# Double-buffered normalised rows for the layer-0 and layer-3 node transposes, with the layer-4 staging copy moved from VectorE to ScalarE

A Trainium2 kernel in raw Bass, reviewed for correctness before it was run.

## The reference

~~~python
import numpy as np
import jax
import jax.numpy as jnp
def _softmax(x, axis=-1):
    return jax.nn.softmax(x, axis=axis)
def _gelu(x):
    return jax.nn.gelu(x, approximate=True)
def _silu(x):
    return jax.nn.silu(x)
def _sigmoid(x):
    return jax.nn.sigmoid(x)
def _layernorm(x, axis=-1, eps=1e-05):
    m = jnp.mean(x, axis=axis, keepdims=True)
    v = jnp.var(x, axis=axis, keepdims=True)
    return (x - m) / jnp.sqrt(v + eps)
def _scatter_add(tgt, idx, src, axis=0):
    return tgt.at[idx].add(src)
def _segment_sum(src, seg, n):
    return jax.ops.segment_sum(src, seg, n)
kernel_name = 'mk_gnn_preln_d4_gnn_r8_b3ed9d'
def setup_inputs(seed: int=0):
    np.random.seed(seed)
    _w = jnp.asarray
    def _rec_inputs():
        import jax
        import jax.numpy as jnp
        _gk = jax.random.key(seed)
        x = -0.000202 + 1 * jax.random.normal(jax.random.fold_in(_gk, 1), (6250, 128), jnp.float32)
        _s = jax.random.randint(jax.random.fold_in(_gk, 2), (50000,), 0, 6250, jnp.int32)
        _d = jax.random.randint(jax.random.fold_in(_gk, 3), (50000,), 0, 6250, jnp.int32)
        _loop = jnp.arange(6250, dtype=jnp.int32)
        src = jnp.concatenate([_s, _d, _loop])
        dst = jnp.concatenate([_d, _s, _loop])
        _o = jnp.argsort(dst, stable=True)
        src = src[_o]
        dst = dst[_o]
        edge_attr3_1x20 = jax.random.uniform(jax.random.fold_in(_gk, 12), (106250, 1, 20), jnp.float32, 0.0, 1)
        edge_weight = jax.random.uniform(jax.random.fold_in(_gk, 14), (106250,), jnp.float32, 0.0, 0.999998)
        edge_weight1 = jax.random.uniform(jax.random.fold_in(_gk, 15), (106250, 1), jnp.float32, 0.0, 0.999999)
        return (x, src, dst, edge_attr3_1x20, edge_weight, edge_weight1)
    x, src, dst, edge_attr3_1x20, edge_weight, edge_weight1 = _rec_inputs()
    def _L0_gnn_setup():
        import jax, jax.numpy as jnp
        import numpy as np
        N_ATOMS = 6250
        N_PAIRS = 75000
        D_FEAT = 128
        D_FILT = 128
        N_RBF = 20
        def ssp(x):
            return jax.nn.softplus(x) - jnp.log(2.0).astype(x.dtype)
        key = jax.random.key(seed)
        ks = jax.random.split(key, 12)
        inp = {'x': jax.random.normal(ks[0], (N_ATOMS, D_FEAT), dtype=jnp.float32), 'pairlist': jax.random.randint(ks[1], (2, N_PAIRS), 0, N_ATOMS, dtype=jnp.int64), 'f_ij': jax.random.uniform(ks[2], (N_PAIRS, 1, N_RBF), dtype=jnp.float32), 'f_ij_cutoff': jax.random.uniform(ks[3], (N_PAIRS, 1), dtype=jnp.float32), 'W_in': jax.random.normal(ks[4], (D_FEAT, D_FILT), dtype=jnp.float32) * 0.05, 'W_f1': jax.random.normal(ks[5], (N_RBF, D_FILT), dtype=jnp.float32) * 0.05, 'b_f1': jnp.zeros((D_FILT,), dtype=jnp.float32), 'W_f2': jax.random.normal(ks[6], (D_FILT, D_FILT), dtype=jnp.float32) * 0.05, 'b_f2': jnp.zeros((D_FILT,), dtype=jnp.float32), 'W_o1': jax.random.normal(ks[7], (D_FILT, D_FEAT), dtype=jnp.float32) * 0.05, 'b_o1': jnp.zeros((D_FEAT,), dtype=jnp.float32), 'W_o2': jax.random.normal(ks[8], (D_FEAT, D_FEAT), dtype=jnp.float32) * 0.05, 'b_o2': jnp.zeros((D_FEAT,), dtype=jnp.float32)}
        return inp
    _L0_gnn_all = _L0_gnn_setup()
    _L0_gnn_in = {k: v for k, v in _L0_gnn_all.items() if k in ('W_in', 'W_f1', 'b_f1', 'W_f2', 'b_f2', 'W_o1', 'b_o1', 'W_o2', 'b_o2')}
    del _L0_gnn_all
    def _L1_gnn_setup():
        import jax, jax.numpy as jnp
        import numpy as np
        N_NODES = 6250
        N_EDGES = 100000
        IN_DIM = 128
        OUT_DIM = 128
        NEG_SLOPE = 0.01
        key = jax.random.key(seed)
        k_h, k_src, k_dst, k_w, k_as, k_ad = jax.random.split(key, 6)
        h = jax.random.normal(k_h, (N_NODES, IN_DIM), dtype=jnp.float32)
        src = jax.random.randint(k_src, (N_EDGES,), 0, N_NODES, dtype=jnp.int32)
        dst = jax.random.randint(k_dst, (N_EDGES,), 0, N_NODES, dtype=jnp.int32)
        gain = float(np.sqrt(2.0))
        std_w = gain * np.sqrt(2.0 / (IN_DIM + OUT_DIM))
        W = jax.random.normal(k_w, (IN_DIM, OUT_DIM), dtype=jnp.float32) * std_w
        std_a = gain * np.sqrt(2.0 / (2 * OUT_DIM + 1))
        a_src = jax.random.normal(k_as, (OUT_DIM,), dtype=jnp.float32) * std_a
        a_dst = jax.random.normal(k_ad, (OUT_DIM,), dtype=jnp.float32) * std_a
        return {'h': h, 'src': src, 'dst': dst, 'W': W, 'a_src': a_src, 'a_dst': a_dst}
    _L1_gnn_all = _L1_gnn_setup()
    _L1_gnn_in = {k: v for k, v in _L1_gnn_all.items() if k in ('W', 'a_src', 'a_dst')}
    del _L1_gnn_all
    def _L2_gnn_setup():
        import jax, jax.numpy as jnp
        import numpy as np
        N_NODES = 12500
        N_EDGES = 200000
        IN_FEATS = 128
        N_HIDDEN = 128
        key = jax.random.key(seed)
        k1, k2, k3, k4 = jax.random.split(key, 4)
        features = jax.random.normal(k1, (N_NODES, IN_FEATS), dtype=jnp.float32)
        src = jax.random.randint(k2, (N_EDGES,), 0, N_NODES, dtype=jnp.int32)
        dst = jax.random.randint(k3, (N_EDGES,), 0, N_NODES, dtype=jnp.int32)
        weight = jax.random.normal(k4, (IN_FEATS, N_HIDDEN), dtype=jnp.float32) * (1.0 / np.sqrt(IN_FEATS))
        bias = jnp.zeros((N_HIDDEN,), dtype=jnp.float32)
        return {'features': features, 'src': src, 'dst': dst, 'weight': weight, 'bias': bias}
    _L2_gnn_all = _L2_gnn_setup()
    _L2_gnn_in = {k: v for k, v in _L2_gnn_all.items() if k in ('weight', 'bias')}
    del _L2_gnn_all
    def _L3_gnn_setup():
        import jax, jax.numpy as jnp
        import numpy as np
        N_NODES = 6250
        NM_SCALE = 3
        def gcn_conv(x, src, dst, ew, W, b, n):
            h = x @ W
            deg = jax.ops.segment_sum(ew, dst, num_segments=n)
            dinv = jnp.where(deg > 0, jax.lax.rsqrt(deg), 0.0)
            norm = dinv[src] * ew * dinv[dst]
            out = jax.ops.segment_sum(h[src] * norm[:, None], dst, num_segments=n)
            return out + b
        def prelu(z, slope):
            return jnp.where(z >= 0, z, slope * z)
        key = jax.random.key(seed)
        ks = jax.random.split(key, 8)
        d_in, d_h = (128, 128)
        E = 100000
        x = jax.random.normal(ks[0], (N_NODES, d_in), dtype=jnp.float32)
        edge_index = jax.random.randint(ks[1], (2, E), 0, N_NODES, dtype=jnp.int64)
        edge_weight = jax.random.uniform(ks[2], (E,), dtype=jnp.float32)
        W0 = jax.random.normal(ks[3], (d_in, d_h), dtype=jnp.float32) / np.sqrt(d_in)
        b0 = jnp.zeros((d_h,), dtype=jnp.float32)
        W1 = jax.random.normal(ks[4], (d_h, d_h), dtype=jnp.float32) / np.sqrt(d_h)
        b1 = jnp.zeros((d_h,), dtype=jnp.float32)
        prelu_w = jnp.full((d_h,), 0.25, dtype=jnp.float32)
        mixing = jnp.full((NM_SCALE, 1), 1.0 / NM_SCALE, dtype=jnp.float32)
        return {'x': x, 'edge_index': edge_index, 'edge_weight': edge_weight, 'W0': W0, 'b0': b0, 'W1': W1, 'b1': b1, 'prelu_w': prelu_w, 'mixing': mixing}
    _L3_gnn_all = _L3_gnn_setup()
    _L3_gnn_in = {k: v for k, v in _L3_gnn_all.items() if k in ('W0', 'b0', 'W1', 'b1', 'prelu_w', 'mixing')}
    del _L3_gnn_all
    return {'x': x, 'src': src, 'dst': dst, 'edge_attr3_1x20': edge_attr3_1x20, 'edge_weight': edge_weight, 'edge_weight1': edge_weight1, 'L0_gnn_W_in': _L0_gnn_in['W_in'], 'L0_gnn_W_f1': _L0_gnn_in['W_f1'], 'L0_gnn_b_f1': _L0_gnn_in['b_f1'], 'L0_gnn_W_f2': _L0_gnn_in['W_f2'], 'L0_gnn_b_f2': _L0_gnn_in['b_f2'], 'L0_gnn_W_o1': _L0_gnn_in['W_o1'], 'L0_gnn_b_o1': _L0_gnn_in['b_o1'], 'L0_gnn_W_o2': _L0_gnn_in['W_o2'], 'L0_gnn_b_o2': _L0_gnn_in['b_o2'], 'L1_gnn_W': _L1_gnn_in['W'], 'L1_gnn_a_src': _L1_gnn_in['a_src'], 'L1_gnn_a_dst': _L1_gnn_in['a_dst'], 'L2_gnn_weight': _L2_gnn_in['weight'], 'L2_gnn_bias': _L2_gnn_in['bias'], 'L3_gnn_W0': _L3_gnn_in['W0'], 'L3_gnn_b0': _L3_gnn_in['b0'], 'L3_gnn_W1': _L3_gnn_in['W1'], 'L3_gnn_b1': _L3_gnn_in['b1'], 'L3_gnn_prelu_w': _L3_gnn_in['prelu_w'], 'L3_gnn_mixing': _L3_gnn_in['mixing']}
def reference(x, src, dst, edge_attr3_1x20, edge_weight, edge_weight1, L0_gnn_W_in, L0_gnn_W_f1, L0_gnn_b_f1, L0_gnn_W_f2, L0_gnn_b_f2, L0_gnn_W_o1, L0_gnn_b_o1, L0_gnn_W_o2, L0_gnn_b_o2, L1_gnn_W, L1_gnn_a_src, L1_gnn_a_dst, L2_gnn_weight, L2_gnn_bias, L3_gnn_W0, L3_gnn_b0, L3_gnn_W1, L3_gnn_b1, L3_gnn_prelu_w, L3_gnn_mixing):
    import jax
    import jax.numpy as jnp
    def _L0_gnn_ref(x, pairlist, f_ij, f_ij_cutoff, W_in, W_f1, b_f1, W_f2, b_f2, W_o1, b_o1, W_o2, b_o2):
        import jax, jax.numpy as jnp
        import numpy as np
        N_ATOMS = 6250
        N_PAIRS = 75000
        D_FEAT = 128
        D_FILT = 128
        N_RBF = 20
        def ssp(x):
            return jax.nn.softplus(x) - jnp.log(2.0).astype(x.dtype)
        n_atoms = x.shape[0]
        h = x @ W_in
        Wij = ssp(f_ij[:, 0, :] @ W_f1 + b_f1) @ W_f2 + b_f2
        idx_i = pairlist[0]
        idx_j = pairlist[1]
        x_ij = h[idx_j] * Wij * f_ij_cutoff
        agg = jax.ops.segment_sum(x_ij, idx_i, num_segments=n_atoms)
        out = ssp(agg @ W_o1 + b_o1) @ W_o2 + b_o2
        return out
    def _L1_gnn_ref(h, src, dst, W, a_src, a_dst):
        import jax, jax.numpy as jnp
        import numpy as np
        N_NODES = 6250
        N_EDGES = 100000
        IN_DIM = 128
        OUT_DIM = 128
        NEG_SLOPE = 0.01
        n = h.shape[0]
        z = h @ W
        e = z[src] @ a_src + z[dst] @ a_dst
        e = jnp.where(e >= 0, e, NEG_SLOPE * e)
        m = jax.ops.segment_max(e, dst, num_segments=n)
        m = jnp.where(jnp.isfinite(m), m, 0.0)
        ex = jnp.exp(e - m[dst])
        denom = jax.ops.segment_sum(ex, dst, num_segments=n)
        denom = jnp.where(denom > 0, denom, 1.0)
        alpha = ex / denom[dst]
        out = jax.ops.segment_sum(alpha[:, None] * z[src], dst, num_segments=n)
        return out
    def _L2_gnn_ref(features, src, dst, weight, bias):
        import jax, jax.numpy as jnp
        import numpy as np
        N_NODES = 12500
        N_EDGES = 200000
        IN_FEATS = 128
        N_HIDDEN = 128
        n = features.shape[0]
        ones_e = jnp.ones(src.shape[0], dtype=features.dtype)
        deg_out = jnp.clip(jax.ops.segment_sum(ones_e, src, num_segments=n), 1.0)
        deg_in = jnp.clip(jax.ops.segment_sum(ones_e, dst, num_segments=n), 1.0)
        h = features * jax.lax.rsqrt(deg_out)[:, None]
        agg = jax.ops.segment_sum(h[src], dst, num_segments=n)
        agg = agg * jax.lax.rsqrt(deg_in)[:, None]
        out = agg @ weight + bias
        return jax.nn.relu(out)
    def _L3_gnn_ref(x, edge_index, edge_weight, W0, b0, W1, b1, prelu_w, mixing):
        import jax, jax.numpy as jnp
        import numpy as np
        N_NODES = 6250
        NM_SCALE = 3
        def gcn_conv(x, src, dst, ew, W, b, n):
            h = x @ W
            deg = jax.ops.segment_sum(ew, dst, num_segments=n)
            dinv = jnp.where(deg > 0, jax.lax.rsqrt(deg), 0.0)
            norm = dinv[src] * ew * dinv[dst]
            out = jax.ops.segment_sum(h[src] * norm[:, None], dst, num_segments=n)
            return out + b
        def prelu(z, slope):
            return jnp.where(z >= 0, z, slope * z)
        n = x.shape[0]
        loop = jnp.arange(n, dtype=edge_index.dtype)
        src = jnp.concatenate([edge_index[0], loop])
        dst = jnp.concatenate([edge_index[1], loop])
        ew = jnp.concatenate([edge_weight, jnp.ones((n,), dtype=edge_weight.dtype)])
        def features(z):
            z = prelu(gcn_conv(z, src, dst, ew, W0, b0, n), prelu_w)
            z = prelu(gcn_conv(z, src, dst, ew, W1, b1, n), prelu_w)
            return z
        feats_T = jnp.stack([features(x) for _ in range(NM_SCALE)])
        coeff = jax.nn.softmax(mixing, axis=0).squeeze(-1)
        return jnp.einsum('tnj,t->nj', feats_T, coeff)
    edge_index = jnp.stack([src, dst])
    h = jnp.maximum(_layernorm(x, axis=-1), 0.0)
    x = x + _L0_gnn_ref(h, edge_index, edge_attr3_1x20, edge_weight1, L0_gnn_W_in, L0_gnn_W_f1, L0_gnn_b_f1, L0_gnn_W_f2, L0_gnn_b_f2, L0_gnn_W_o1, L0_gnn_b_o1, L0_gnn_W_o2, L0_gnn_b_o2)
    h = jnp.maximum(_layernorm(x, axis=-1), 0.0)
    x = x + _L1_gnn_ref(h, src, dst, L1_gnn_W, L1_gnn_a_src, L1_gnn_a_dst)
    h = jnp.maximum(_layernorm(x, axis=-1), 0.0)
    x = x + _L2_gnn_ref(h, src, dst, L2_gnn_weight, L2_gnn_bias)
    h = jnp.maximum(_layernorm(x, axis=-1), 0.0)
    x = x + _L3_gnn_ref(h, edge_index, edge_weight, L3_gnn_W0, L3_gnn_b0, L3_gnn_W1, L3_gnn_b1, L3_gnn_prelu_w, L3_gnn_mixing)
    return x
_drawn_inputs = setup_inputs
def setup_inputs(seed=0):
    import zlib
    import numpy as np
    out = dict(_drawn_inputs(seed))
    spreads = {'L0_gnn_b_f1': (0.0, 0.8),
     'L0_gnn_b_f2': (0.0, 0.376),
     'L0_gnn_b_o1': (0.0, 2.0),
     'L0_gnn_b_o2': (0.0, 0.8),
     'L2_gnn_bias': (0.0, 0.8),
     'L3_gnn_b0': (0.0, 0.8),
     'L3_gnn_b1': (0.0, 0.8),
     'L3_gnn_prelu_w': (0.25, 0.6),
     'L3_gnn_mixing': (0.3333333432674408, 0.6)}
    factors = {'edge_attr3_1x20': 8.0,
     'edge_weight': 101.779,
     'edge_weight1': 7.336,
     'L0_gnn_W_f1': 3.969,
     'L0_gnn_W_f2': 3.333,
     'L1_gnn_a_src': 25.388,
     'L1_gnn_a_dst': 37.439,
     'L3_gnn_W0': 2.866,
     'L3_gnn_W1': 2.917}
    for name, (base, spread) in spreads.items():
        noise = np.random.default_rng([zlib.crc32(name.encode()), seed]).standard_normal(out[name].shape)
        drawn = base * np.exp(spread * noise) if base else spread * noise
        out[name] = jnp.asarray(drawn.astype(out[name].dtype))
    for name, factor in factors.items():
        out[name] = (out[name] * factor).astype(out[name].dtype)
    return out
~~~

## The kernel before

This version passed the check below.

Parts that the change does not touch are left out, as marked.

~~~python
from contextlib import ExitStack
import numpy as np
import concourse.bass as bass
from concourse import mybir
F32 = mybir.dt.float32
BF16 = mybir.dt.bfloat16
I32 = mybir.dt.int32
ALU = mybir.AluOpType
ACT = mybir.ActivationFunctionType
AX = mybir.AxisListType
P = 128
D = 128
TILES = 8
CHUNK = P * TILES
ROWS = 4
SUMS = 4
NODES_PER_BATCH = 7
EPS = 1e-5
NO_NODE = -1
SLOPE_GAT = 0.01
F16 = mybir.dt.float16
SLOTS = 12
GROUP = 4
TURN = 2 * GROUP
# ... lines 25 to 43 left out
class Mix:
# ... lines 45 to 55 left out
    def applied(self, group):
        return group + self.index * (self.chunks // GROUP)
    def rows(self, use):
        return use * (16 * self.thin) + 16 * (self.rows0 * (self.chunks // ROWS))
    def indices(self, use):
# ... lines 61 to 64 left out
def build_program(nc, a, out):
    N, _ = a["x"].shape
    E_COLS = a["src"].shape[1]
    CHUNKS = E_COLS // TILES
    BLOCKS = -(-N // P)
    FULL = N // P
    REST = N - FULL * P
    NPAD = BLOCKS * P
    RBF = a["attr"].shape[0]
    RB1 = RBF + 1
    NJ = BLOCKS // NODES_PER_BATCH
    BJ = NODES_PER_BATCH
    BW = BJ * P
    HALF = BW // 2
    TW = D + 4
    ONE, ZS, ZD = D, D + 1, D + 2
    LOW = 64
    ACC = NPAD + P
    MIX = a["mixing"].shape[1]
    HIS = BLOCKS + BLOCKS % 2
    KEYS = HIS * SLOTS
    SEG = GROUP * SLOTS
    PLANE = HIS * SEG
    GROUPS = CHUNKS // GROUP
    STORED = 2
# ... lines 90 to 93 left out
    tables = [nc.dram_tensor(f"table_{n}", [NPAD if n > 1 else ACC, TW if n == 1 else D], F32, kind="Internal").ap()
              for n in range(5)]
    adjacency = nc.dram_tensor("adjacency", [GROUPS, P, STORED * PLANE], F32, kind="Internal").ap()
    sums_dram = [nc.dram_tensor(f"sums_{q}", [ACC, TW], F32, kind="Internal").ap() for q in range(SUMS)]
    with ExitStack() as ctx:
        def sb(name, cols, dt=F32, rows=P):
            return ctx.enter_context(nc.sbuf_tensor(name, [rows, cols], dt))
        def pb(name, cols, dt=F32):
            return ctx.enter_context(nc.psum_tensor(name, [P, cols], dt))
        def sem(name):
            return ctx.enter_context(nc.semaphore(name))
        def sems(prefix, names):
            return {n: sem(f"{prefix}_{n}") for n in names.split()}
        X = sb("X", BLOCKS * D)
# ... lines 108 to 112 left out
        G = [sb(f"G{r}", TILES * TW) for r in range(ROWS)]
# ... lines 114 to 122 left out
        S = [sb(f"S{k}", CHUNK) for k in range(2)]
# ... lines 124 to 137 left out
        W = {n: early[:, q * D:(q + 1) * D] for q, n in enumerate(("in", "f2", "o1", "o2"))}
# ... lines 139 to 169 left out
        SW = BJ * TW
        sums_at = [[G[q][:, 0:SW] for q in range(SUMS)], [top[:, (1 + q) * CHUNK:(1 + q) * CHUNK + SW] for q in range(SUMS)]]
        dst_row = [top[:, (2 + r) * CHUNK:(3 + r) * CHUNK].bitcast(I32) for r in range(ROWS)]
        src_row = [acc[:, r * CHUNK:(r + 1) * CHUNK].bitcast(I32) for r in range(ROWS)]
        same = [stage[:, k * CHUNK:(k + 1) * CHUNK] for k in range(2)]
        earlier = stage[:, 2 * CHUNK:3 * CHUNK]
        src_i = top[:, 0:E_COLS].bitcast(I32)
        h_win = [early[:, (9 + r) * D:(10 + r) * D] for r in range(ROWS)]
# ... lines 178 to 186 left out
        gather_f = sb("gather_f", TILES)
        dup = {n: sb(f"dup_{n}", TILES) for n in ("count", "is", "away", "to")}
        tri = sb("tri", P)
        pidx = sb("pidx", 1)
        pidx_i = sb("pidx_i", 1, I32)
        trash = sb("trash", 1)
        bf2_part = [sb(f"bf2_part{k}", D, BF16) for k in range(3)]
        bf2_rows = sb("bf2_rows", D, BF16)
        ones16 = sb("ones16", P, BF16)
        far = [G[q][:, 0:E_COLS] for q in range(4)]
        parts_i = G[0][:, 0:E_COLS].bitcast(I32)
        score = sb("score", 2 * BJ)
        deg = sb("deg", 2 * BLOCKS)
        degroot = sb("degroot", 2 * BLOCKS)
        dinv = sb("dinv", 2 * BLOCKS)
        positive = sb("positive", BLOCKS)
        ZERO = ACC // P * TW // 12
        zeros = rest[:, 0:ZERO]
        h7 = big[0][:, 0:BW]
        lhs7 = big[1][:, 0:BW]
        t7 = big[2][:, 0:BW]
        u7 = big[3][:, 0:BW]
        v7 = big[4][:, 0:BW]
        psA = pb("psA", 1024)
        psB = pb("psB", 1024)
        psC = pb("psC", 512)
        psD = pb("psD", 512)
        psE = pb("psE", 512)
        psF = pb("psF", 512)
        iota_ps = psB[:, 512:512 + P]
        tri_ps = psF[:, 0:P]
        src_ps = psF[:, P:P + TILES]
        node_ps = psF[:, P + TILES:P + TILES + 1]
        decay_ps = psB[:, 512 + P:512 + 2 * P]
        ex_ps = psB[:, 512 + 2 * P:512 + 2 * P + TILES]
        loaded = sem("loaded")
        pool_consts = sem("pool_consts")
        dve_link = sem("dve_link")
        x_tail = sem("x_tail")
        pro = sems("pro", "columns rows mix_max mix_exp to_reduce reduced flag scores")
        turns = sem("turns")
        idx_in = [sem(f"idx_in{r}") for r in range(ROWS)]
# ... lines 229 to 235 left out
        phases = (
            f"{norm} h tr lhs prod rows",
            f"tr turned mm abs relu exp ln lhs prod upd resid {norm} h scored kept",
            f"counts1 deg1 root1 lhs prod upd resid {norm} rows",
            f"counts1 deg1 root1 lhs prod upd biased resid {norm} h tr turned rows",
            "lhs prod upd biased neg prelu h tr turned rows",
            "lhs prod upd biased neg prelu resid")
        node_sems = {name: sem(f"node_{name}") for name in sorted({m.strip("1") for p in phases for m in p.split()})}
        nd, counted = [], dict.fromkeys(node_sems, 0)
        for phase in phases:
            names = {m.strip("1"): 1 if m.endswith("1") else NJ for m in phase.split()}
            nd.append({m: Counter(node_sems[m], counted[m]) for m in names})
            for m, n in names.items():
                counted[m] += n
        l0 = sems("l0", "pre abs exp ln ssp wij node_id spread rows rows_kept msg same compared "
                        "away moved to idx summed_low summed out_low out src_kept gidx_f gidx gathered over")
        rows_at = [sem(f"rows_at{r}") for r in range(ROWS)]
# ... lines 253 to 266 left out
        TABLE_DMAS = [NJ + 1, NJ + 3, 2 * NJ + 3, 3 * NJ + 3, 4 * NJ + 3]
        TURNS = CHUNKS // ROWS
        LOADS = [(t[:, :], what) for t, what in (
# ... lines 270 to 281 left out
        def every_block(eng, over, every_chunk, every_step, credit=False, steps=BLOCKS):
# ... lines 283 to 299 left out
            if credit:
                eng.wait_ge(over, CHUNKS * steps + 1)
        def all_turns(eng, body):
            for i in range(CHUNKS // TURN):
                body(i)
# ... lines 305 to 328 left out
        def done_before(eng, semaphore, st, depth):
            if not st.general and not (isinstance(st.s, int) and st.s < depth):
                eng.wait_ge(semaphore, st.s + (1 - depth))
        def batches(eng, body):
            body(0)
            with eng.Fori(1, NJ) as j:
                body(j)
        def skewed(eng, first_half, second_half):
            first_half(0)
            first_half(1)
# ... lines 339 to 344 left out
        def reached(eng, counter, n):
            eng.wait_ge(counter.sem, n + counter.base)
        def batch_before(eng, counter, j):
            if not (isinstance(j, int) and j == 0):
                reached(eng, counter, j)
# ... lines 350 to 394 left out
        def counted_in(j):
            at = BW - 4 * P + j // 2 * BJ
            return turned_in(j)[1][0][:, at:at + BJ]
        def batch(j, width=D):
            return bass.ds(j * (BJ * width), BJ * width)
        block = ctx.enter_context(nc.Block())
        @block.sync
        def _(sp):
# ... lines 403 to 407 left out
            for to, what in LOADS:
                sp.dma_start(to, what).then_inc(loaded, 16)
            sp.wait_ge(pro["flag"], 1)
            general = sp.value_load(flag_i[0:1, 0:1], min_val=0, max_val=1)
            def write_table(n):
                def one(j):
                    reached(sp, nd[n]["rows"], j + 1)
                    sp.dma_start(tables[n][bass.ds(j * BW, BW), :].rearrange("(b p) f -> p b f", p=P),
                                 tiles(stage[:, batch(j)], BJ)).then_inc(table_out, 16)
                with sp.Fori(0, NJ) as j:
                    one(j)
# ... lines 419 to 446 left out
            write_table(0)
            sp.dma_start(tables[0][NPAD:ACC, :], stage[:, 0:D]).then_inc(table_out, 16)
            sp.wait_ge(table_out, 16 * TABLE_DMAS[0])
            walk(sp, general, l0["over"], [(load_edges, 0), (load_window, 0)], [load_edges], [], 0, steps=1)
# ... lines 451 to 458 left out
            sp.dma_start(tables[1][0:NPAD, :].rearrange("(b p) f -> p b f", p=P),
                         tiles(stage[:, 0:BLOCKS * TW], BLOCKS)).then_inc(table_out, 16)
            sp.dma_start(tables[1][NPAD:ACC, :], stage[:, 0:TW]).then_inc(table_out, 16)
            sp.wait_ge(table_out, 16 * TABLE_DMAS[1])
            walk(sp, general, l1["added"], [(load_indices(1), 0), (load_zd, 2)], [load_indices(1)], [load_zd], 2)
            def load_thin_indices(n):
                m = mixes[n]
                def turn(i):
                    for k in range(TURN):
# ... lines 468 to 470 left out
                        else:
                            sp.wait_ge(mrows[at.r], m.rows(at.use))
                        sp.dma_start(idx[at.r][:, m.dense:TILES], a["src"][:, at.from_tile(m.dense)]).then_inc(midx[at.r], 16)
                        if m.stored and k % GROUP == GROUP - 1 and not (at.first and at.g == 0):
# ... lines 475 to 504 left out
            if REST:
                sp.dma_start(out[FULL * P:N, :], X[0:REST, FULL * D:BLOCKS * D]).then_inc(out_done, 16)
            sp.wait_ge(out_done, 16 * (NJ + (REST > 0)))
        @block.gpsimd
        def _(pool):
            pool.memset(ident[:, :], 0.0).then_inc(pool_consts, 1)
            pool.memset(ones[:, :], 1.0).then_inc(pool_consts, 1)
            pool.iota(iota_i[:, :], pattern=[[1, P]], base=0, channel_multiplier=0).then_inc(pool_consts, 1)
# ... lines 513 to 582 left out
            for n in range(1, 5):
# ... lines 584 to 592 left out
                else:
                    with pool.If(general > 0):
                        every_block(pool, overs[n], [g], [])
                    with pool.Else():
                        all_turns(pool, thin_gathers(n))
        @block.scalar
        def _(act):
            A = nc.scalar
            def normalized(n, to_stage=False):
                def body(j):
                    s = nd[n]
                    if n == 1:
                        for b in range(BJ):
                            ins = A.activation(stage[:, bass.ds(j * (BJ * TW) + b * TW, D)], X[:, bass.ds(j * BW + b * D, D)],
                                               ACT.Relu, bias=col["bias"][:, bass.ds(j * BJ + b, 1)],
                                               scale=col["scale"][:, bass.ds(j * BJ + b, 1)])
                        ins.then_inc(s["h"].sem, 1)
                        return
                    if not to_stage:
                        batch_before(act, s["tr"] if n in (0, 3) else s["rows"], j)
                        if n == 3:
                            batch_before(act, s["rows"], j)
                    for b in range(BJ):
                        at = bass.ds(j * BW + b * D, D)
                        to = stage[:, at] if to_stage else h7[:, b * D:(b + 1) * D]
                        ins = A.activation(to, X[:, at], ACT.Relu,
                                           bias=col["bias"][:, bass.ds(j * BJ + b, 1)],
                                           scale=col["scale"][:, bass.ds(j * BJ + b, 1)])
                    ins.then_inc((s["rows"] if to_stage else s["h"]).sem, 1)
                return body
            def turned_to_lhs(n):
                def body(j):
                    reached(act, nd[n]["tr"], j + 1)
                    batch_before(act, nd[n]["prod"], j)
                    A.copy(lhs7, psA[:, 0:BW]).then_inc(nd[n]["lhs"].sem, 1)
                return body
            def turned_to_acc(n):
                def body(j):
                    reached(act, nd[n]["tr"], j + 1)
                    act.sem_inc(turns, 1)
                    A.copy(acc[:, batch(j)], psA[:, 0:BW]).then_inc(nd[n]["turned"].sem, 1)
                return body
            def acc_to_lhs(n):
                def body(j):
                    batch_before(act, nd[n]["prod"], j)
                    act.sem_inc(turns, 1)
                    A.copy(lhs7, acc[:, batch(j)]).then_inc(nd[n]["lhs"].sem, 1)
                return body
            def sqrt_of(n):
                reached(act, nd[n]["stats"], 1)
                A.activation(col["std"][:, :], col["var"][:, :], ACT.Sqrt).then_inc(nd[n]["std"].sem, 1)
                reached(act, nd[n]["cols"], 1)
            def roots_of_degrees(n):
                reached(act, nd[n]["deg"], 1)
                A.activation(degroot[:, :], deg[:, :], ACT.Sqrt).then_inc(nd[n]["root"].sem, 1)
            act.wait_ge(pro["mix_max"], 1)
            A.activation(mix[:, 3:6], mix[:, 0:3], ACT.Exp, bias=mix[:, 6:7]).then_inc(pro["mix_exp"], 1)
            sqrt_of(0)
            rows_of, lhs_of = normalized(0), turned_to_lhs(0)
            def table_rows_0(j):
                reached(act, nd[0]["prod"], j + 1)
                act.sem_inc(turns, 1)
                A.copy(stage[:, batch(j)], psB[:, 0:BW]).then_inc(nd[0]["rows"].sem, 1)
            rows_of(0)
            lhs_of(0)
            with act.Fori(1, NJ) as j:
                rows_of(j)
                table_rows_0(j - 1)
                lhs_of(j)
            table_rows_0(NJ - 1)
            act.wait_ge(pro["flag"], 1)
            general = act.value_load(flag_i[0:1, 0:1], min_val=0, max_val=1)
            def filter_ssp(st):
                ready(act, l0["pre"], st)
                done_before(act, l0["ssp"], st, 1)
                A.activation(big[2][:, :], psA[:, :], ACT.Abs).then_inc(l0["abs"], 1)
                ready(act, l0["abs"], st)
                A.activation(big[3][:, :], big[2][:, :], ACT.Exp, scale=-1.0).then_inc(l0["exp"], 1)
                ready(act, l0["exp"], st)
                A.activation(big[1][:, :], big[3][:, :], ACT.Ln, scale=0.5, bias=half[:, 0:1]).then_inc(l0["ln"], 1)
            def keep_rows(st):
                ready(act, l0["rows"], st)
                if not isinstance(st.c, int) or st.c >= ROWS:
                    for q in range(SUMS):
                        act.wait_ge(summed[q], (st.c - (ROWS - 1)) * (16 * TILES // SUMS))
                for t in range(TILES):
# ... lines 679 to 689 left out
            def sums_kept(st):
                ready(act, l0["summed_low"], st)
                A.copy(tiles(G[st.r][:, :])[:, 0:TILES // 2, 0:D], tiles(psE[:, :], TILES // 2)).then_inc(l0["out_low"], 1)
                ready(act, l0["summed"], st)
                A.copy(tiles(G[st.r][:, :])[:, TILES // 2:TILES, 0:D], tiles(psE[:, :], TILES // 2)).then_inc(l0["out"], 1)
            act.wait_ge(begun, 1)
            act.preload_act_table_set("natural_log_exp_and_others")
# ... lines 697 to 704 left out
            def output_ssp(j):
                reached(act, s["mm"], j + 1)
                batch_before(act, s["lhs"], j)
                ps = tiles(psA[:, :], 2)[:, :, 0:HALF]
                A.activation(tiles(t7, 2), ps, ACT.Abs, bias=bo1[:, 0:1]).then_inc(s["abs"].sem, 1)
                A.activation(tiles(h7, 2), ps, ACT.Relu, bias=bo1[:, 0:1]).then_inc(s["relu"].sem, 1)
                reached(act, s["abs"], j + 1)
                A.activation(u7, t7, ACT.Exp, scale=-1.0).then_inc(s["exp"].sem, 1)
                reached(act, s["exp"], j + 1)
                A.activation(v7, u7, ACT.Ln, scale=0.5, bias=half[:, 0:1]).then_inc(s["ln"].sem, 1)
            for j in range(NJ + 1):
                if j < NJ:
# ... lines 717 to 728 left out
            def onehot_turned(st):
                ready(act, l1["masked"], st)
                done_before(act, l1["edge"], st, 2)
                A.activation(big[1 + slot(st)][:, :], psA[:, :], ACT.Sign).then_inc(l1["st"], 1)
            def exps(st):
                ready(act, l1["arg"], st)
# ... lines 735 to 737 left out
            def node_sums(st):
                ready(act, l1["nm"], st)
                done_before(act, l1["tr"], st, 1)
                A.copy(nm_sb[:, 0:TW], psE[:, 0:TW]).then_inc(l1["nm_sb"], 1)
            act.wait_ge(begun, 2)
            act.preload_act_table_set("exp_and_others")
            walk(act, general, l1["added"], [(diagonals, 0), (exps, 1), (onehot_turned, 0), (node_sums, 1)],
                 [], [diagonals, onehot_turned, exps, node_sums], 1)
            def dense_kept(n):
                m = mixes[n]
                def turn(i):
                    for k in range(TURN):
                        at = Spot(i, k)
                        if m.stored and k % GROUP == 0 and not at.first:
                            act.wait_ge(adj_moved[at.g], i * 16)
                        for j in range(m.built):
                            act.wait_ge(mixed["counted"], m.made(at.c, j + 1))
                            A.copy(dense_at(at.g, m.loaded + j, k % GROUP),
                                   counts_in((k * m.built + j) % 2)).then_inc(mixed["kept"], 1)
                return turn
            def mixed_act(n):
                with act.If(general > 0):
                    pass
                with act.Else():
                    act.wait_ge(begun, n + 1)
                    all_turns(act, dense_kept(n))
                    if mixes[n].stored:
                        act.wait_ge(adj_moved[0], 16 * (GROUPS // 2))
            roots_of_degrees(2)
            act.wait_ge(acc_ready, 2)
            batches(act, acc_to_lhs(2))
            sqrt_of(2)
            batches(act, normalized(2, to_stage=True))
            mixed_act(2)
            act.wait_ge(acc_ready, 3)
            roots_of_degrees(3)
            batches(act, acc_to_lhs(3))
            sqrt_of(3)
            rows_of, acc_of = normalized(3), turned_to_acc(3)
            batches(act, lambda j: (rows_of(j), acc_of(j)))
            mixed_act(3)
            act.wait_ge(acc_ready, 4)
            lhs_of, acc_of4 = acc_to_lhs(4), turned_to_acc(4)
            skewed(act, lhs_of, acc_of4)
            mixed_act(4)
            act.wait_ge(acc_ready, 5)
            batches(act, acc_to_lhs(5))
        @block.tensor
        def _(pe):
            M = nc.tensor
            def batch_transposes(n, j):
                s = nd[n]
                reached(pe, s["h"], j + 1)
                batch_before(pe, s["lhs"] if n == 0 else s["turned"], j)
                for b in range(BJ):
                    ins = M.transpose(psA[:, b * P:(b + 1) * P], h7[:, b * D:(b + 1) * D], ident[:, :])
                ins.then_inc(s["tr"].sem, 1)
            def batch_products(n, w, j):
                s = nd[n]
                reached(pe, s["lhs"], j + 1)
                batch_before(pe, s["rows"] if n == 0 else s["upd"], j)
                for b in range(BJ):
                    ins = M.matmul(psB[:, b * D:(b + 1) * D], lhs7[:, b * P:(b + 1) * P], w[:, :],
                                   start=True, stop=True)
                ins.then_inc(s["prod"].sem, 1)
            pe.wait_ge(pool_consts, 6)
            pe.wait_ge(pro["columns"], 1)
            M.matmul(psC[:, 0:E_COLS // 2], ones[0:1, :], dst[0:1, 0:E_COLS // 2], start=True, stop=True)
            M.matmul(psF[:, 0:E_COLS // 2], ones[0:1, :], dst[0:1, E_COLS // 2:E_COLS], start=True,
                     stop=True).then_inc(pro["rows"], 1)
            pe.wait_ge(pro["columns"], 2)
            M.matmul(psD[:, 0:P], ones[:, :], tmp[0][:, :], start=True, stop=True)
            M.matmul(psE[:, 0:P], ones[:, :], tmp[1][:, :], start=True, stop=True).then_inc(pro["rows"], 1)
            batches(pe, lambda j: (batch_transposes(0, j), batch_products(0, W["in"], j)))
            pe.wait_ge(pro["flag"], 1)
            general = pe.value_load(flag_i[0:1, 0:1], min_val=0, max_val=1)
            def filter_one(st):
                pe.wait_ge(rows_at[st.r], 48 * (st.turn + 1))
                done_before(pe, l0["ssp"], st, 1)
                for q in range(2):
                    ins = M.matmul(psA[:, q * 512:(q + 1) * 512], wf1[:, :], attr[st.r][:, q * 512:(q + 1) * 512],
                                   start=True, stop=True)
                ins.then_inc(l0["pre"], 1)
            def window_rows(st):
                ready(pe, l0["spread"], st)
                pe.wait_ge(h_in[st.r], 16 * (st.turn + 1))
                done_before(pe, l0["rows_kept"], st, 1)
                for t in range(TILES):
                    half_bank = (psC, psD)[t // (TILES // 2)]
                    at = t % (TILES // 2) * D
                    ins = M.matmul(half_bank[:, at:at + D], S[st.k][:, t * P:(t + 1) * P], h_win[st.r][:, :],
                                   start=True, stop=True)
                ins.then_inc(l0["rows"], 1)
            def filter_two(st):
                ready(pe, l0["ssp"], st)
# ... lines 833 to 857 left out
            def table_sums_turned(j):
# ... lines 859 to 867 left out
                for q in range(SUMS):
                    ins = M.matmul(counted_in(j), ident[:, :], tiles(sums_at[j % 2][q], BJ)[:, :, D],
                                   start=(q == 0), stop=(q == SUMS - 1))
                ins.then_inc(nd[1]["tr"].sem, 1)
            s = nd[1]
            def output_network(j):
# ... lines 874 to 912 left out
            def sums_turned(st):
# ... lines 914 to 917 left out
                M.matmul(psF[0:LOW + 2, 2 * P:3 * P], nm_sb[:, TW - (LOW + 2):TW], ident[:, :],
                         start=True, stop=True).then_inc(l1["tr"], 1)
            pe.wait_ge(begun, 2)
            walk(pe, general, l1["added"], [(per_edge, 1), (masked_scores, 0), (sums_turned, 2), (weighted_rows, 1)],
                 [], [masked_scores, per_edge, weighted_rows, sums_turned], 2)
            def mixed_turn(n):
# ... lines 924 to 935 left out
                def gathered_sums(at, k):
                    pe.wait_ge(s["onehot"], at.c + 1)
                    pe.wait_ge(mrows[at.r], m.rows(at.use + 1))
                    if not (at.first and k < 2):
                        pe.wait_ge(s["added"], at.c - 1)
# ... lines 941 to 971 left out
            def weighted_pass(n):
# ... lines 973 to 981 left out
                pe.wait_ge(begun, n + 1)
                with pe.If(general > 0):
                    every_block(pe, s["added"], [], [sums])
                with pe.Else():
                    turn, tail = mixed_turn(n)
                    all_turns(pe, turn)
                    tail()
            pe.wait_ge(acc_ready, 2)
            for b in range(BLOCKS):
                ins = M.transpose(psC[:, b:b + 1], den[0:1, b * P:(b + 1) * P], ident[0:1, 0:1])
            ins.then_inc(nd[2]["counts"].sem, 1)
            for b in range(BLOCKS):
                ins = M.transpose(psD[:, 2 * b:2 * b + 2], degrow[:, b * P:(b + 1) * P], ident[LOW:LOW + 2, LOW:LOW + 2])
            ins.then_inc(nd[3]["counts"].sem, 1)
            batches(pe, lambda j: batch_products(2, W["gat"], j))
            weighted_pass(2)
            pe.wait_ge(acc_ready, 3)
            batches(pe, lambda j: batch_products(3, W["gc"], j))
            batches(pe, lambda j: batch_transposes(3, j))
            weighted_pass(3)
            pe.wait_ge(acc_ready, 4)
            skewed(pe, lambda j: batch_products(4, W["g0"], j), lambda j: batch_transposes(4, j))
            weighted_pass(4)
            pe.wait_ge(acc_ready, 5)
            batches(pe, lambda j: batch_products(5, W["g1"], j))
        @block.vector
        def _(dve):
            V = nc.vector
            if REST:
                V.memset(X[:, FULL * D:BLOCKS * D], 0.0).then_inc(x_tail, 1)
            V.memset(half[:, :], 0.5)
            for k in range(ROWS):
                V.memset(attr[k][:, :], 1.0)
            V.memset(zeros, 0.0).then_inc(zeroed, 1)
            dve.wait_ge(loaded, 16 * (len(LOADS) + 1 + (REST > 0)))
            dve.wait_ge(pool_consts, 6)
            link(V.tensor_copy(dst[:, :], dst_i[:, :]))
# ... lines 1019 to 1021 left out
            link(V.tensor_tensor_reduce(tmp[3][:, :], W["gat"][:, :], rowb["adst"][:, :], 1.0, 0.0, ALU.mult, ALU.add,
                                        vcol[:, 1:2]))
            V.tensor_scalar(tmp[0][:, :], ident[:, :], vcol[:, 0:1], None, ALU.mult)
            V.tensor_scalar(tmp[1][:, :], ident[:, :], vcol[:, 1:2], None, ALU.mult).then_inc(pro["columns"], 1)
            link(V.tensor_reduce(mix[:, 7:8], mix[:, 0:3], AX.X, ALU.max))
            link(V.tensor_scalar(mix[:, 6:7], mix[:, 7:8], -1.0, None, ALU.mult))
# ... lines 1028 to 1062 left out
            def local_dst(st, s):
                base = first[:, bass.ds(st.c, 1)] if st.w is None else wbase[:, bass.ds(st.w, 1)]
                V.tensor_scalar(dloc[slot(st)][:, :], dst[:, st.cols], base, None, ALU.subtract).then_inc(s["dloc"], 1)
            def onehot(st, s, reader, to, depth=2):
                ready(dve, s["dloc"], st)
                done_before(dve, reader, st, depth)
# ... lines 1069 to 1103 left out
            V.tensor_scalar(wbase[:, :], iota[:, 0:BLOCKS], float(P), None, ALU.mult)
            dve.wait_ge(pro["rows"], 2)
            V.tensor_copy(vsrc[:, :], psD[:, 0:P])
            V.tensor_copy(vdst[:, :], psE[:, 0:P])
            dve.wait_ge(pro["rows"], 1)
            half_chunks = CHUNKS // 2
            for q, bank_ in enumerate((psC, psF)):
# ... lines 1111 to 1164 left out
            def scatter_indices(st):
# ... lines 1166 to 1177 left out
                ready(dve, l0["away"], st)
                V.tensor_tensor(dup["to"][:, :], dup["is"][:, :], dup["away"][:, :], ALU.mult).then_inc(l0["moved"], 1)
                ready(dve, l0["moved"], st)
                V.tensor_tensor(dup["is"][:, :], dup["to"][:, :], srcf[:, st.cols], ALU.add).then_inc(l0["to"], 1)
                ready(dve, l0["to"], st)
                if not st.general and not (isinstance(st.c, int) and st.c < ROWS):
# ... lines 1184 to 1207 left out
            def output_ssp_summed(j):
                reached(dve, s1["ln"], j + 1)
                reached(dve, s1["relu"], j + 1)
                batch_before(dve, s1["prod"], j)
                V.tensor_tensor(lhs7, h7, v7, ALU.add).then_inc(s1["lhs"].sem, 1)
            def node_1(j):
                reached(dve, s1["prod"], j + 1)
                V.tensor_tensor(tiles(w7, BJ), tiles(psB[:, 0:BW], BJ), over_blocks(rowb["bo2"][:, :]),
                                ALU.add).then_inc(s1["upd"].sem, 1)
                reached(dve, s1["upd"], j + 1)
                V.tensor_tensor(X[:, batch(j)], X[:, batch(j)], w7, ALU.add).then_inc(s1["resid"].sem, 1)
                reached(dve, s1["resid"], j + 1)
                block_stats(j).then_inc(s1["bn"].sem, 1)
# ... lines 1221 to 1258 left out
            def largest(st):
                ready(dve, l1["st"], st)
                V.tensor_reduce(mcol["mx"][slot(st)][:, 0:1], psA[:, :], AX.X, ALU.max).then_inc(l1["mx"], 1)
            held = {}
            def new_maxima(st):
# ... lines 1264 to 1352 left out
            def node_2(j):
# ... lines 1354 to 1356 left out
                reached(dve, s2["upd"], j + 1)
                V.tensor_tensor(X[:, batch(j)], X[:, batch(j)], t7, ALU.add).then_inc(s2["resid"].sem, 1)
                reached(dve, s2["resid"], j + 1)
                block_stats(j).then_inc(s2["bn"].sem, 1)
# ... lines 1361 to 1373 left out
            def mixed_turns(n):
# ... lines 1375 to 1396 left out
                def add_gathered(at, spread):
# ... lines 1398 to 1401 left out
                    if spread is not None:
                        dve.wait_ge(mixed["spread"], spread)
                    V.tensor_tensor(acc[:, to], acc[:, to], (psD, psE)[at.k][:, 0:P], ALU.add).then_inc(s["added"], 1)
                def add_dense(at, k, t, added):
                    to = bass.ds(clamped_node(at.c, t), SLOTS)
# ... lines 1407 to 1434 left out
            def weighted_pass(n):
                s = lw[n]
                hot = plain_onehot(s) if mixes[n].counts else weighted_onehot(s, ew)
                def add(st):
                    add_sums(st, s)
                with dve.If(general > 0):
                    every_block(dve, s["added"], [], [hot, add], credit=True)
                with dve.Else():
                    mixed_turns(n)
                dve.sem_inc(acc_ready, 1)
            weighted_pass(2)
            s3 = nd[3]
            counts = dcount[:, :].rearrange("p (b o) -> p b o", o=2)
            V.tensor_scalar(deg[:, 0:BLOCKS], counts[:, :, 1], 1.0, None, ALU.max)
# ... lines 1449 to 1451 left out
            reciprocal_roots(3)
            link(V.tensor_tensor(dinv[:, BLOCKS:2 * BLOCKS], dinv[:, BLOCKS:2 * BLOCKS], positive[:, :], ALU.mult))
            def scaled_and_biased(s, j, first_col, bias):
                reached(dve, s["prod"], j + 1)
                V.tensor_tensor(tiles(t7, BJ), tiles(psB[:, 0:BW], BJ),
                                along(dinv[:, bass.ds(j * BJ + first_col, BJ)], D), ALU.mult).then_inc(s["upd"].sem, 1)
                reached(dve, s["upd"], j + 1)
                V.tensor_tensor(tiles(t7, BJ), tiles(t7, BJ), over_blocks(bias[:, :]), ALU.add).then_inc(s["biased"].sem, 1)
                reached(dve, s["biased"], j + 1)
            def node_3(j):
                scaled_and_biased(s3, j, 0, rowb["gc"])
                V.scalar_tensor_tensor(out=X[:, batch(j)], in0=t7, scalar=0.0, in1=X[:, batch(j)], op0=ALU.max,
                                       op1=ALU.add).then_inc(s3["resid"].sem, 1)
                reached(dve, s3["resid"], j + 1)
                block_stats(j).then_inc(s3["bn"].sem, 1)
            batches(dve, node_3)
            reached(dve, s3["bn"], NJ)
            norm_columns(3, dinv[:, BLOCKS:2 * BLOCKS])
            def rows_to_stage(s):
                def body(j):
                    reached(dve, s["h"], j + 1)
                    V.tensor_copy(stage[:, batch(j)], h7).then_inc(s["rows"].sem, 1)
                return body
            batches(dve, rows_to_stage(s3))
            start_pass(3, "resid bn rows turned")
            weighted_pass(3)
            def prelu(s, j, bias):
                scaled_and_biased(s, j, BLOCKS, bias)
                V.scalar_tensor_tensor(out=tiles(u7, BJ), in0=tiles(t7, BJ), scalar=0.0,
                                       in1=over_blocks(rowb["slope"][:, :]), op0=ALU.min,
                                       op1=ALU.mult).then_inc(s["neg"].sem, 1)
                reached(dve, s["neg"], j + 1)
                V.scalar_tensor_tensor(out=t7, in0=t7, scalar=0.0, in1=u7, op0=ALU.max,
                                       op1=ALU.add).then_inc(s["prelu"].sem, 1)
                reached(dve, s["prelu"], j + 1)
            s4 = nd[4]
            def node_4(j):
                prelu(s4, j, rowb["b0"])
                batch_before(dve, s4["tr"], j)
                V.tensor_tensor(tiles(h7, BJ), tiles(t7, BJ), along(dinv[:, bass.ds(j * BJ + BLOCKS, BJ)], D),
                                ALU.mult).then_inc(s4["h"].sem, 1)
                rows_to_stage(s4)(j)
            batches(dve, node_4)
            start_pass(4, "rows turned")
            weighted_pass(4)
            def node_5(j):
                batch_before(dve, nd[5]["resid"], j)
                prelu(nd[5], j, rowb["b1"])
                V.scalar_tensor_tensor(out=X[:, batch(j)], in0=t7, scalar=csum[:, 0:1], in1=X[:, batch(j)],
                                       op0=ALU.mult, op1=ALU.add).then_inc(nd[5]["resid"].sem, 1)
            batches(dve, node_5)
def kernel(**inputs):
    import concourse.bacc as bacc
    from concourse.bass_utils import run_bass_kernel_spmd
    def edges(name, fill):
        v = np.asarray(inputs[name]).reshape(-1)
        pad = -v.shape[0] % (CHUNK * ROWS)
        v = np.pad(v, (0, pad), constant_values=fill)
        return v.reshape(-1, P).transpose(1, 0)
    def edge_rows(name, fill):
# ... lines 1512 to 1516 left out
    attr = attr.transpose(1, 0)
    row = lambda name: np.asarray(inputs[name]).reshape(1, -1)
    column = lambda name: np.asarray(inputs[name]).reshape(-1, 1)
    whole = lambda name: np.asarray(inputs[name])
    nodes = inputs["x"].shape[0]
    assert nodes % P
# ... lines 1523 to 1536 left out
    a = {k[3:]: nc.dram_tensor(k, v.shape, mybir.dt.from_np(v.dtype), kind="ExternalInput").ap()
         for k, v in arrays.items()}
    out = nc.dram_tensor("out", arrays["in_x"].shape, F32, kind="ExternalOutput").ap()
# ... lines 1540 to 1543 left out
~~~

## The change

The change lets ScalarE normalise batch j+1 while TensorE is still transposing batch j. In phases 0 and 3 the normalised rows alternate between two buffers (`h7`/`t7` and `h7`/`u7`), and the loops are unrolled in Python so that the buffer is chosen by `j % 2`. In phase 4 the copy of `h7` into `stage` moves from VectorE to ScalarE, behind the copy of the transposed rows, which takes one pass off the busy VectorE chain. The waits are restated for a depth of two, and `node_4` gains a wait on `rows`.

~~~diff
--- before.py
+++ after.py
@@ -206,8 +206,9 @@
         lhs7 = big[1][:, 0:BW]
         t7 = big[2][:, 0:BW]
         u7 = big[3][:, 0:BW]
         v7 = big[4][:, 0:BW]
+        h_turn = {0: [h7, t7], 3: [h7, u7]}
         psA = pb("psA", 1024)
         psB = pb("psB", 1024)
         psC = pb("psC", 512)
         psD = pb("psD", 512)
@@ -608,14 +609,15 @@
                                                scale=col["scale"][:, bass.ds(j * BJ + b, 1)])
                         ins.then_inc(s["h"].sem, 1)
                         return
                     if not to_stage:
-                        batch_before(act, s["tr"] if n in (0, 3) else s["rows"], j)
-                        if n == 3:
-                            batch_before(act, s["rows"], j)
+                        if j >= 2:
+                            reached(act, s["tr"], j - 1)
+                        if n == 3 and j >= 2:
+                            reached(act, s["rows"], j - 1)
                     for b in range(BJ):
                         at = bass.ds(j * BW + b * D, D)
-                        to = stage[:, at] if to_stage else h7[:, b * D:(b + 1) * D]
+                        to = stage[:, at] if to_stage else h_turn[n][j % 2][:, b * D:(b + 1) * D]
                         ins = A.activation(to, X[:, at], ACT.Relu,
                                            bias=col["bias"][:, bass.ds(j * BJ + b, 1)],
                                            scale=col["scale"][:, bass.ds(j * BJ + b, 1)])
                     ins.then_inc((s["rows"] if to_stage else s["h"]).sem, 1)
@@ -653,12 +655,13 @@
                 reached(act, nd[0]["prod"], j + 1)
                 act.sem_inc(turns, 1)
                 A.copy(stage[:, batch(j)], psB[:, 0:BW]).then_inc(nd[0]["rows"].sem, 1)
             rows_of(0)
-            lhs_of(0)
-            with act.Fori(1, NJ) as j:
-                rows_of(j)
-                table_rows_0(j - 1)
+            for j in range(NJ):
+                if j + 1 < NJ:
+                    rows_of(j + 1)
+                if j > 0:
+                    table_rows_0(j - 1)
                 lhs_of(j)
             table_rows_0(NJ - 1)
             act.wait_ge(pro["flag"], 1)
             general = act.value_load(flag_i[0:1, 0:1], min_val=0, max_val=1)
@@ -773,13 +776,21 @@
             roots_of_degrees(3)
             batches(act, acc_to_lhs(3))
             sqrt_of(3)
             rows_of, acc_of = normalized(3), turned_to_acc(3)
-            batches(act, lambda j: (rows_of(j), acc_of(j)))
+            for j in range(NJ + 1):
+                if j < NJ:
+                    rows_of(j)
+                if j > 0:
+                    acc_of(j - 1)
             mixed_act(3)
             act.wait_ge(acc_ready, 4)
             lhs_of, acc_of4 = acc_to_lhs(4), turned_to_acc(4)
-            skewed(act, lhs_of, acc_of4)
+            def acc_and_stage(j):
+                acc_of4(j)
+                reached(act, nd[4]["h"], j + 1)
+                A.copy(stage[:, batch(j)], h7).then_inc(nd[4]["rows"].sem, 1)
+            skewed(act, lhs_of, acc_and_stage)
             mixed_act(4)
             act.wait_ge(acc_ready, 5)
             batches(act, acc_to_lhs(5))
         @block.tensor
@@ -788,10 +799,11 @@
             def batch_transposes(n, j):
                 s = nd[n]
                 reached(pe, s["h"], j + 1)
                 batch_before(pe, s["lhs"] if n == 0 else s["turned"], j)
+                h_now = h_turn[n][j % 2] if n in h_turn else h7
                 for b in range(BJ):
-                    ins = M.transpose(psA[:, b * P:(b + 1) * P], h7[:, b * D:(b + 1) * D], ident[:, :])
+                    ins = M.transpose(psA[:, b * P:(b + 1) * P], h_now[:, b * D:(b + 1) * D], ident[:, :])
                 ins.then_inc(s["tr"].sem, 1)
             def batch_products(n, w, j):
                 s = nd[n]
                 reached(pe, s["lhs"], j + 1)
@@ -807,9 +819,11 @@
                      stop=True).then_inc(pro["rows"], 1)
             pe.wait_ge(pro["columns"], 2)
             M.matmul(psD[:, 0:P], ones[:, :], tmp[0][:, :], start=True, stop=True)
             M.matmul(psE[:, 0:P], ones[:, :], tmp[1][:, :], start=True, stop=True).then_inc(pro["rows"], 1)
-            batches(pe, lambda j: (batch_transposes(0, j), batch_products(0, W["in"], j)))
+            for j in range(NJ):
+                batch_transposes(0, j)
+                batch_products(0, W["in"], j)
             pe.wait_ge(pro["flag"], 1)
             general = pe.value_load(flag_i[0:1, 0:1], min_val=0, max_val=1)
             def filter_one(st):
                 pe.wait_ge(rows_at[st.r], 48 * (st.turn + 1))
@@ -996,9 +1010,10 @@
             batches(pe, lambda j: batch_products(2, W["gat"], j))
             weighted_pass(2)
             pe.wait_ge(acc_ready, 3)
             batches(pe, lambda j: batch_products(3, W["gc"], j))
-            batches(pe, lambda j: batch_transposes(3, j))
+            for j in range(NJ):
+                batch_transposes(3, j)
             weighted_pass(3)
             pe.wait_ge(acc_ready, 4)
             skewed(pe, lambda j: batch_products(4, W["g0"], j), lambda j: batch_transposes(4, j))
             weighted_pass(4)
@@ -1466,14 +1481,11 @@
                 block_stats(j).then_inc(s3["bn"].sem, 1)
             batches(dve, node_3)
             reached(dve, s3["bn"], NJ)
             norm_columns(3, dinv[:, BLOCKS:2 * BLOCKS])
-            def rows_to_stage(s):
-                def body(j):
-                    reached(dve, s["h"], j + 1)
-                    V.tensor_copy(stage[:, batch(j)], h7).then_inc(s["rows"].sem, 1)
-                return body
-            batches(dve, rows_to_stage(s3))
+            for j in range(NJ):
+                reached(dve, s3["h"], j + 1)
+                V.tensor_copy(stage[:, batch(j)], h_turn[3][j % 2]).then_inc(s3["rows"].sem, 1)
             start_pass(3, "resid bn rows turned")
             weighted_pass(3)
             def prelu(s, j, bias):
                 scaled_and_biased(s, j, BLOCKS, bias)
@@ -1487,11 +1499,11 @@
             s4 = nd[4]
             def node_4(j):
                 prelu(s4, j, rowb["b0"])
                 batch_before(dve, s4["tr"], j)
+                batch_before(dve, s4["rows"], j)
                 V.tensor_tensor(tiles(h7, BJ), tiles(t7, BJ), along(dinv[:, bass.ds(j * BJ + BLOCKS, BJ)], D),
                                 ALU.mult).then_inc(s4["h"].sem, 1)
-                rows_to_stage(s4)(j)
             batches(dve, node_4)
             start_pass(4, "rows turned")
             weighted_pass(4)
             def node_5(j):
~~~

## The check

The check is the build for the chip, then a run in the instruction-level simulator with its race detector on. The run must end, and the outputs must be finite and agree with the reference within bounds. The ways it can end:

A. it passes
B. a data race: two accesses to the same memory (SBUF, PSUM or DRAM) that nothing orders, a PSUM bank conflict among them
C. a semaphore race: a wait that different increments can meet, or an increment or clear that is not ordered with a wait and can change what the wait sees
D. deadlock or hang: instructions wait on each other for ever, whether the build finds the cycle, the simulator stops, or the run times out
E. NaN or inf turns up in an output or on the way
F. wrong values: finite, but they differ from the reference by more than the check allows
G. a read of memory that was never written or still holds another tile's data, or an access out of bounds
H. the build refuses the kernel: no space, an operand or instruction that the hardware rules do not allow, or a check of the builder such as low-precision accumulation
I. the chip stops the program with an error

## The review, before the run

Sizes: N = 6250 gives BLOCKS = 49, BJ = 7, NJ = 7 and BW = 896.

**Phase 0, ScalarE and TensorE.** The ScalarE order is rows 0, rows 1, lhs 0, rows 2, table 0, lhs 1, and so on.
- Batch j writes `h_turn[0][j % 2]`, last read by transpose j-2. `reached(act, s["tr"], j - 1)` means transposes 0 to j-2 are done. Safe.
- `psA`: transpose j waits for `lhs` ≥ j.
- `lhs7`: copy j waits for `prod` ≥ j.
- `psB`: product j waits for `rows` ≥ j.
- No cycle: transpose 0 needs only `h` ≥ 1, and every later wait points at earlier work.
- `t7` is written at j = 1 with no wait beyond `cols`. Any other prologue uses of `big[2]` would lie in omitted lines, so this is only partly closed.

**Phase 3.** Rows j ≥ 2 wait for `tr` ≥ j-1 and `rows` ≥ j-1, which covers both readers of the buffer: the TensorE transpose and the VectorE copy to `stage`.
- `acc_of(j - 1)` waits for `tr` ≥ j. Transpose j waits for `turned` ≥ j.
- VectorE rewrites `u7` in `node_4` only after `start_pass(3, "resid bn rows turned")`, so the odd transposes are finished by then.

**Counts.** `h`, `tr`, `turned` and `rows` each still get seven increments per phase, so the Counter bases hold. `turns` gets the same number as before. In phase 4 `rows` has ScalarE as its only incrementer, after all phase-3 increments (`acc_ready` ≥ 4).

**Phase 4, `h7`.** ScalarE reads it after `reached(act, nd[4]["h"], j + 1)`. VectorE rewrites it after `tr` ≥ j and `rows` ≥ j. Both readers are covered.
- No deadlock: `node_4(j)` waits on `rows` only after `prod` ≥ j+1. Product j is then done, so transpose j-1 can proceed, then ScalarE's stage copy j-1.

**Phase 4, `t7`: the place that deserves the least trust.**
- The last VectorE instruction of `node_4(j)` now multiplies `t7` by `dinv` into `h7` and increments `h`.
- The next VectorE instruction is the first of `node_4(j + 1)`. It writes `tiles(t7, BJ)` from `psB` after `reached(dve, s["prod"], j + 1)`, whose count is j+2 in terms of the earlier batch.
- Before the change, `rows_to_stage(s4)(j)` stood between them and began with `reached(dve, s["h"], j + 1)`. That wait retired the read of `t7`. It left together with the copy.
- The new `batch_before(dve, s4["rows"], j)` comes after `prelu`, so after `t7` has been overwritten up to three times.
- `prod` does not replace it. Product j+1 needs `lhs` ≥ j+2 and `upd` ≥ j+1, and `upd` is raised four VectorE instructions before the `h7` multiply. Example: with `skewed`, product 1 precedes transpose 0, so `prod` = 2 can hold before `h` = 1.
- The read of `t7` at j and its overwrite at j+1 are thus ordered only by the queue.

Does queue order satisfy this check? The kernel's own habit says no. `node_5` has the same shape: its last instruction reads `t7`, and the next batch rewrites it. It opens with `batch_before(dve, nd[5]["resid"], j)`. The X batches are disjoint, so that wait serves only this write-after-read. `node_1` and `node_3` likewise wait on `resid` before their scratch is rewritten.

The Trainium skill's "VectorE: DVE Perf Modes" says the drain between VectorE operations is not a data-visibility fence. Its measured case is read-after-write, so what remains uncertain is whether the detector also reports a same-engine write-after-read.

**Other points.** `stage` in phase 4 is written by ScalarE after `acc_ready` ≥ 4, which follows the use of table 3. The `h_turn[n]` lookups are lazy, so register-valued j in phases 2 and 4 never reaches `j % 2` or `j >= 2`. Dtypes, shapes and arithmetic are unchanged. If the race were ignored, the values would probably be right.

Chances: A 22%, B 70%, C 2%, D 2%, E 0.5%, F 2%, G 0.5%, H 1%, I 0%.

Forecast: B.

## The result

The version failed with a data race.

~~~text
RaceCondition: Single-core race (core 0)
WRITE(arena) without proper synchronization with prior op READ(arena) which is DVE instruction #8419, but this WRITE is only synchronized with DVE instructions through #8418.
Prior Instruction I-56850 : DVE TensorTensor wait:S[node_prelu]>=1 out=[dt.float32@arena_set+7364:[[14532, 128], [1, 896]]] in=[dt.float32@arena_set+9412:[[14532, 128], [1, 896]], dt.float32@dinv_set+49:[[98, 128], [1, 7], [0, 128]]] op=AluOpType.mult  update:S[node_h]++1
Current Instruction I-56859 : DVE TensorTensor out=[dt.float32@arena_set+9412:[[14532, 128], [1, 896]]] in=[dt.float32@psB_set:[[1024, 128], [1, 896]], dt.float32@dinv_set:R[DVE_tmp_56866][[98, 128], [1, 7], [0, 128]]] op=AluOpType.mult  update:S[node_upd]++1
~~~

## The repair

A later version passed the same check. Against the failing version:

~~~diff
--- before.py
+++ after.py
@@ -1492,18 +1492,19 @@
                 V.scalar_tensor_tensor(out=tiles(u7, BJ), in0=tiles(t7, BJ), scalar=0.0,
                                        in1=over_blocks(rowb["slope"][:, :]), op0=ALU.min,
                                        op1=ALU.mult).then_inc(s["neg"].sem, 1)
                 reached(dve, s["neg"], j + 1)
                 V.scalar_tensor_tensor(out=t7, in0=t7, scalar=0.0, in1=u7, op0=ALU.max,
                                        op1=ALU.add).then_inc(s["prelu"].sem, 1)
                 reached(dve, s["prelu"], j + 1)
             s4 = nd[4]
             def node_4(j):
+                batch_before(dve, s4["h"], j)
                 prelu(s4, j, rowb["b0"])
                 batch_before(dve, s4["tr"], j)
                 batch_before(dve, s4["rows"], j)
                 V.tensor_tensor(tiles(h7, BJ), tiles(t7, BJ), along(dinv[:, bass.ds(j * BJ + BLOCKS, BJ)], D),
                                 ALU.mult).then_inc(s4["h"].sem, 1)
             batches(dve, node_4)
             start_pass(4, "rows turned")
             weighted_pass(4)
             def node_5(j):
~~~

## Why

**Where it happens.** The race is in phase 4, inside `node_4`, between two VectorE instructions that use `t7`.

- **The prior instruction** is the last one of `node_4(0)`. It multiplies `tiles(t7, BJ)` by `dinv` into `tiles(h7, BJ)` and increments `node_h`.
  - The tool prints `wait:S[node_prelu]>=1`. Phase 4 is the first phase whose list names `prelu`, so the base is 0 and `j + 1` = 1 gives j = 0.
  - The literal offset `dinv_set+49` agrees: `j * BJ + BLOCKS` is 49 at j = 0.
  - The input `arena_set+9412` is `t7` and the output `arena_set+7364` is `h7`, two `big` buffers of 1024 columns apart.
- **The current instruction** writes `arena_set+9412` from `psB_set` and increments `node_upd`. That is the first multiply in `scaled_and_biased`.
  - Its `dinv` operand is addressed through a register, so it lies in the `Fori` body that `batches(dve, node_4)` builds.
  - The trip is j = 1. At j = 2, the waits of trip 1 on `upd`, `biased`, `neg` and `prelu` would have taken VectorE past #8418.

**Why nothing orders them.** The multiply of batch 0 waits on `prelu`, which retires what came before it. Nothing then retires the multiply itself, so the write is "only synchronized with DVE instructions through #8418" while the read is #8419.

Before the change, `rows_to_stage(s4)(j)` ended `node_4`, and its `reached(dve, s["h"], j + 1)` made VectorE wait for the multiply. That wait existed for the copy's read of `h7`. It also protected `t7`, and it was deleted with the copy.

The waits that remain do not replace it:

- `reached(dve, s["prod"], j + 1)` does not imply `h`. Product 1 needs `lhs` ≥ 2 and `upd` ≥ 1, and `upd` of batch 0 is raised four VectorE instructions before the `h7` multiply.
- The moved copy on ScalarE waits on `h`, but that orders ScalarE, not VectorE.
- The new `batch_before(dve, s4["rows"], j)` would imply that the previous multiply is done. It stands after `prelu`, so after `t7` has been written three times.

**The repair.** One line is added at the top of `node_4`: `batch_before(dve, s4["h"], j)`. It does nothing at j = 0. From j = 1 it waits until j increments of `h` have arrived in this phase. In phase 4 `h` is raised only by this multiply, so the wait holds until the multiply of batch j-1 has completed. The overwrite of `t7` then comes after it.

This is a real ordering and not a way round the checker. It cannot wait on itself, because the awaited increment belongs to an earlier instruction. After the last batch, ScalarE's `rows` copy already depends on `h`.

**What has nothing to do with it.** The repair leaves everything else as it was, and that version passed. So the alternation through `h_turn` in phases 0 and 3, the unrolled loops, the restated depth-two waits and the ScalarE copy in `acc_and_stage` are not at fault. `batch_before(dve, s4["rows"], j)` stays where it is, because it guards `h7` against ScalarE's read.

**Not settled.** The failing run stopped at the race, so it does not show whether its output values would have been wrong.

## On a chip

Nothing shown settles whether a chip would be harmed. The Trainium skill's "VectorE: DVE Perf Modes" calls the drain between VectorE operations a start-to-start gap and denies that it is a data-visibility fence; the harm it measures is a same-engine read-after-write, whereas this is a write-after-read. Both instructions walk the same 896 columns in the same order, so harm looks unlikely from the code, but that is not run.

## The review in hindsight

The review was right in letter and in place. The deciding step was to ask what the deleted call had done besides its copy: "That wait retired the read of `t7`. It left together with the copy." It then tested two of the remaining waits as replacements. It rejected `prod` with the case in which `prod` = 2 holds before `h` = 1, and it rejected the new `rows` wait because it stands after `prelu`.

The main doubt it kept was whether the detector reports a write-after-read within one engine. The kernel's own `batch_before(dve, nd[5]["resid"], j)` in `node_5`, with the `resid` waits of `node_1` and `node_3`, was the evidence it used to lean towards yes, and the tool's message confirms that reading. The phase-0 use of `t7` that it left partly closed passed unchanged in the later version.

## What to carry to other kernels

When an instruction moves to another engine, list every hazard that its wait covered on the old engine, not only the operand it read. A wait removed with a copy may have been the only thing retiring an earlier read of a different buffer. The race detector in this check reported a write-after-read between two VectorE instructions here, so for a scratch buffer reused on the next loop trip, check that a wait (or, for readers on the writer's own engine, an explicit drain) retires every reader of the previous trip, on whichever engine, before its first writer. A wait for such a reader placed after that writer does not help.
